# Raw-semaphore cross-attention and state-scan kernel: five-engine software pipeline over 32 batches, with setup folding, split-float32r scores and an unrolled scan

A Trainium2 kernel in raw Bass, reviewed for correctness before it was run.

## The reference

~~~python
import numpy as np
import jax
import jax.numpy as jnp
def _softmax(x, axis=-1):
    return jax.nn.softmax(x, axis=axis)
def _gelu(x):
    return jax.nn.gelu(x, approximate=True)
def _silu(x):
    return jax.nn.silu(x)
def _sigmoid(x):
    return jax.nn.sigmoid(x)
def _layernorm(x, axis=-1, eps=1e-05):
    m = jnp.mean(x, axis=axis, keepdims=True)
    v = jnp.var(x, axis=axis, keepdims=True)
    return (x - m) / jnp.sqrt(v + eps)
def _scatter_add(tgt, idx, src, axis=0):
    return tgt.at[idx].add(src)
def _segment_sum(src, seg, n):
    return jax.ops.segment_sum(src, seg, n)
kernel_name = 'mk_xattn_seq_d1_seqx_r4_bfd49b'
def setup_inputs(seed: int=0):
    np.random.seed(seed)
    _w = jnp.asarray
    def _rec_inputs():
        import jax
        import jax.numpy as jnp
        _rk = jax.random.key(seed)
        x = 7.22e-05 + 1 * jax.random.normal(jax.random.fold_in(_rk, 1), (32, 256, 256), jnp.float32)
        _lenS = 256 - jax.random.randint(jax.random.fold_in(_rk, 7), (32,), 0, max(1, 256 // 4) + 1, jnp.int32)
        _lenS2 = 256 - jax.random.randint(jax.random.fold_in(_rk, 8), (32,), 0, max(1, 256 // 4) + 1, jnp.int32)
        _ctx_1024P = jax.random.normal(jax.random.fold_in(_rk, 11), (32, 16, 256), jnp.float32)
        _ctx_1024c = jax.random.dirichlet(jax.random.fold_in(_rk, 511), 0.3 * jnp.ones((16,), jnp.float32), (32, 256))
        _ctx_1024t = jnp.einsum('bsk,bkd->bsd', _ctx_1024c, _ctx_1024P)
        _ctx_1024t = _ctx_1024t * jax.lax.rsqrt(jnp.mean(jnp.square(_ctx_1024t)) + 1e-12) * 0.953939
        ctx_1024 = 4.13588e-05 + 0.999923 * (_ctx_1024t + 0.3 * jax.random.normal(jax.random.fold_in(_rk, 611), (32, 256, 256), jnp.float32))
        itok_BxS2_4_31999 = jax.random.randint(jax.random.fold_in(_rk, 12), (32, 256), 4, 8000, jnp.int32)
        _ctxb_2048x64P = jax.random.normal(jax.random.fold_in(_rk, 13), (32, 16, 64), jnp.float32)
        _ctxb_2048x64c = jax.random.dirichlet(jax.random.fold_in(_rk, 513), 0.3 * jnp.ones((16,), jnp.float32), (32, 256))
        _ctxb_2048x64t = jnp.einsum('bsk,bkd->bsd', _ctxb_2048x64c, _ctxb_2048x64P)
        _ctxb_2048x64t = _ctxb_2048x64t * jax.lax.rsqrt(jnp.mean(jnp.square(_ctxb_2048x64t)) + 1e-12) * 0.953939
        ctxb_2048x64 = 0.50053 + 0.288505 * (_ctxb_2048x64t + 0.3 * jax.random.normal(jax.random.fold_in(_rk, 613), (32, 256, 64), jnp.float32))
        return (x, ctx_1024, itok_BxS2_4_31999, ctxb_2048x64)
    x, ctx_1024, itok_BxS2_4_31999, ctxb_2048x64 = _rec_inputs()
    def _L0_xattn_setup():
        import jax, jax.numpy as jnp
        import numpy as np
        BATCH, T, H, S, P, NH = (4, 512, 256, 64, 64, 8)
        HD = H // NH
        def _layernorm(x, g, b):
            mu = jnp.mean(x, axis=-1, keepdims=True)
            var = jnp.mean((x - mu) ** 2, axis=-1, keepdims=True)
            return (x - mu) * jax.lax.rsqrt(var + 1e-05) * g + b
        def _mha(q_in, kv_in, W_qkv, b_qkv, W_o, b_o):
            Wq, Wk, Wv = jnp.split(W_qkv, 3, axis=0)
            bq, bk, bv = jnp.split(b_qkv, 3, axis=0)
            def heads(x, W, b):
                y = x @ W.T + b
                return y.reshape(y.shape[0], y.shape[1], NH, HD).transpose(0, 2, 1, 3)
            q, k, v = (heads(q_in, Wq, bq), heads(kv_in, Wk, bk), heads(kv_in, Wv, bv))
            scores = jnp.einsum('bhqd,bhkd->bhqk', q, k) * (1.0 / np.sqrt(HD))
            attn = jax.nn.softmax(scores, axis=-1)
            out = jnp.einsum('bhqk,bhkd->bhqd', attn, v)
            out = out.transpose(0, 2, 1, 3).reshape(q_in.shape)
            return out @ W_o.T + b_o
        key = jax.random.key(seed)
        ks = jax.random.split(key, 16)
        sH = 1.0 / np.sqrt(H)
        d = {}
        d['builder_state'] = jax.random.normal(ks[0], (BATCH, T, H), jnp.float32)
        d['base_state'] = jax.random.normal(ks[1], (BATCH, T, H), jnp.float32)
        d['input_ids'] = jax.random.randint(ks[2], (BATCH, T), 0, 8000)
        d['program_probs'] = jax.random.uniform(ks[3], (BATCH, T, P), jnp.float32)
        d['A'] = jax.random.normal(ks[4], (S, S), jnp.float32) * (0.5 / np.sqrt(S))
        d['Bmat'] = jax.random.normal(ks[5], (H, S), jnp.float32) * sH
        d['Cmat'] = jax.random.normal(ks[6], (S, H), jnp.float32) * (1.0 / np.sqrt(S))
        d['W_in'] = jax.random.normal(ks[7], (H, H), jnp.float32) * sH
        d['b_in'] = jnp.zeros((H,), jnp.float32)
        d['W_qkv'] = jax.random.normal(ks[8], (3 * H, H), jnp.float32) * sH
        d['b_qkv'] = jnp.zeros((3 * H,), jnp.float32)
        d['W_o'] = jax.random.normal(ks[9], (H, H), jnp.float32) * sH
        d['b_o'] = jnp.zeros((H,), jnp.float32)
        d['W_prog'] = jax.random.normal(ks[10], (H, P), jnp.float32) * (1.0 / np.sqrt(P))
        d['b_prog'] = jnp.zeros((H,), jnp.float32)
        d['g1'] = jnp.ones((H,), jnp.float32)
        d['beta1'] = jnp.zeros((H,), jnp.float32)
        d['g2'] = jnp.ones((H,), jnp.float32)
        d['beta2'] = jnp.zeros((H,), jnp.float32)
        return d
    _L0_xattn_all = _L0_xattn_setup()
    _L0_xattn_in = {k: v for k, v in _L0_xattn_all.items() if k in ('A', 'Bmat', 'Cmat', 'W_in', 'b_in', 'W_qkv', 'b_qkv', 'W_o', 'b_o', 'W_prog', 'b_prog', 'g1', 'beta1', 'g2', 'beta2')}
    del _L0_xattn_all
    return {'x': x, 'ctx_1024': ctx_1024, 'itok_BxS2_4_31999': itok_BxS2_4_31999, 'ctxb_2048x64': ctxb_2048x64, 'L0_xattn_A': _L0_xattn_in['A'], 'L0_xattn_Bmat': _L0_xattn_in['Bmat'], 'L0_xattn_Cmat': _L0_xattn_in['Cmat'], 'L0_xattn_W_in': _L0_xattn_in['W_in'], 'L0_xattn_b_in': _L0_xattn_in['b_in'], 'L0_xattn_W_qkv': _L0_xattn_in['W_qkv'], 'L0_xattn_b_qkv': _L0_xattn_in['b_qkv'], 'L0_xattn_W_o': _L0_xattn_in['W_o'], 'L0_xattn_b_o': _L0_xattn_in['b_o'], 'L0_xattn_W_prog': _L0_xattn_in['W_prog'], 'L0_xattn_b_prog': _L0_xattn_in['b_prog'], 'L0_xattn_g1': _L0_xattn_in['g1'], 'L0_xattn_beta1': _L0_xattn_in['beta1'], 'L0_xattn_g2': _L0_xattn_in['g2'], 'L0_xattn_beta2': _L0_xattn_in['beta2']}
def reference(x, ctx_1024, itok_BxS2_4_31999, ctxb_2048x64, L0_xattn_A, L0_xattn_Bmat, L0_xattn_Cmat, L0_xattn_W_in, L0_xattn_b_in, L0_xattn_W_qkv, L0_xattn_b_qkv, L0_xattn_W_o, L0_xattn_b_o, L0_xattn_W_prog, L0_xattn_b_prog, L0_xattn_g1, L0_xattn_beta1, L0_xattn_g2, L0_xattn_beta2):
    import jax
    import jax.numpy as jnp
    def _L0_xattn_ref(builder_state, base_state, input_ids, program_probs, A, Bmat, Cmat, W_in, b_in, W_qkv, b_qkv, W_o, b_o, W_prog, b_prog, g1, beta1, g2, beta2):
        import jax, jax.numpy as jnp
        import numpy as np
        BATCH, T, H, S, P, NH = (4, 512, 256, 64, 64, 8)
        HD = H // NH
        def _layernorm(x, g, b):
            mu = jnp.mean(x, axis=-1, keepdims=True)
            var = jnp.mean((x - mu) ** 2, axis=-1, keepdims=True)
            return (x - mu) * jax.lax.rsqrt(var + 1e-05) * g + b
        def _mha(q_in, kv_in, W_qkv, b_qkv, W_o, b_o):
            Wq, Wk, Wv = jnp.split(W_qkv, 3, axis=0)
            bq, bk, bv = jnp.split(b_qkv, 3, axis=0)
            def heads(x, W, b):
                y = x @ W.T + b
                return y.reshape(y.shape[0], y.shape[1], NH, HD).transpose(0, 2, 1, 3)
            q, k, v = (heads(q_in, Wq, bq), heads(kv_in, Wk, bk), heads(kv_in, Wv, bv))
            scores = jnp.einsum('bhqd,bhkd->bhqk', q, k) * (1.0 / np.sqrt(HD))
            attn = jax.nn.softmax(scores, axis=-1)
            out = jnp.einsum('bhqk,bhkd->bhqd', attn, v)
            out = out.transpose(0, 2, 1, 3).reshape(q_in.shape)
            return out @ W_o.T + b_o
        residual = builder_state
        x = _layernorm(builder_state, g1, beta1)
        base_n = _layernorm(base_state, g1, beta1)
        x = residual + _mha(x, base_n, W_qkv, b_qkv, W_o, b_o)
        residual = x
        xn = _layernorm(x, g2, beta2)
        U = (xn @ W_in.T + b_in) @ Bmat
        def step(s, u_t):
            s = jax.nn.silu(s @ A.T) + u_t
            return (s, s)
        _, states = jax.lax.scan(step, jnp.zeros((builder_state.shape[0], S), U.dtype), U.transpose(1, 0, 2))
        ssm_out = jnp.einsum('tbs,sh->bth', states, Cmat)
        x = residual + ssm_out
        mod = program_probs.mean(axis=1) @ W_prog.T + b_prog
        return x + mod[:, None, :]
    x = _L0_xattn_ref(x, ctx_1024, itok_BxS2_4_31999, ctxb_2048x64, L0_xattn_A, L0_xattn_Bmat, L0_xattn_Cmat, L0_xattn_W_in, L0_xattn_b_in, L0_xattn_W_qkv, L0_xattn_b_qkv, L0_xattn_W_o, L0_xattn_b_o, L0_xattn_W_prog, L0_xattn_b_prog, L0_xattn_g1, L0_xattn_beta1, L0_xattn_g2, L0_xattn_beta2)
    return x
_drawn_inputs = setup_inputs
def setup_inputs(seed=0):
    import zlib
    import numpy as np
    out = dict(_drawn_inputs(seed))
    spreads = {'L0_xattn_b_in': (0.0, 0.1),
     'L0_xattn_b_qkv': (0.0, 0.1),
     'L0_xattn_b_o': (0.0, 0.1),
     'L0_xattn_b_prog': (0.0, 0.1),
     'L0_xattn_g1': (1.0, 0.2),
     'L0_xattn_beta1': (0.0, 0.1),
     'L0_xattn_g2': (1.0, 0.2),
     'L0_xattn_beta2': (0.0, 0.1)}
    factors = {}
    for name, (base, spread) in spreads.items():
        noise = np.random.default_rng([zlib.crc32(name.encode()), seed]).standard_normal(out[name].shape)
        drawn = base * np.exp(spread * noise) if base else spread * noise
        out[name] = jnp.asarray(drawn.astype(out[name].dtype))
    for name, factor in factors.items():
        out[name] = (out[name] * factor).astype(out[name].dtype)
    return out
~~~

## The kernel

A first version; none has passed the check yet.

The kernel runs the whole layer for 32 batches with hand-placed semaphores. Gains and biases are folded into the weights during setup. A slot pipeline then loads batch s+3, normalises s+2, projects s+1, attends s and finishes s-1, each engine in its own instruction stream. Scores use float32r with hi/lo parts of q and k stacked into a 128-row contraction, and the softmax shift enters the transposed logits as a rank-one matmul. The scan keeps y and u in one `yu` tensor, so a single matmul with `aT2` gives the next state, and a last pass multiplies by `c2` and adds the residual.

~~~python
from contextlib import ExitStack
import concourse.bass as bass
from concourse import mybir
F32 = mybir.dt.float32
F32R = mybir.dt.float32r
ALU = mybir.AluOpType
ACT = mybir.ActivationFunctionType
AX = mybir.AxisListType
P = 128
EPS = 1e-5
def xattn_seq_kernel(nc, x, ctx_in, itok, probs, A, Bmat, Cmat, W_in, b_in, W_qkv, b_qkv, W_o, b_o,
                     W_prog, b_prog, g1, beta1, g2, beta2, out):
    B, T, H = x.shape
    S = A.shape[0]
    PR = probs.shape[2]
    HD = 32
    NH = H // HD
    NG = H // P
    NJ = P // HD
    NC = T // P
    SCALE = float(HD) ** -0.5
    TQ = P // B
    SCAN_UNROLL = 15
    assert (T - 1) % SCAN_UNROLL == 0 and 2 * S == P
    stack = ExitStack()
    with stack:
        def sb(name, shape, dt=F32):
            return stack.enter_context(nc.sbuf_tensor(name, shape, dt))
        def sem(name):
            return stack.enter_context(nc.semaphore(name))
        def sem2(name):
            return [sem(f"{name}{i}") for i in range(2)]
        ident = sb("ident", [P, P])
        sel_head = sb("sel_head", [P, NH], F32R)
        ones_hd = sb("ones_hd", [P, HD])
        minus_half = sb("minus_half", [P, 4])
        wT = sb("wT", [P, NG, 3 * H])
        woT = sb("woT", [P, NG, H])
        wu_raw = sb("wu_raw", [P, NG, S])
        wu = sb("wu", [P, NG, S])
        aT2 = sb("aT2", [P, S])
        c2 = sb("c2", [P, H])
        wprogT = sb("wprogT", [PR, H])
        vecs = sb("vecs", [P, 5, NG])
        bqk_perm = sb("bqk_perm", [P, 4])
        bv_nat = sb("bv_nat", [P, NG])
        bqk = sb("bqk", [P, 4])
        bv = sb("bv", [P, NG])
        bu = sb("bu", [P, 1])
        bo = sb("bo", [P, H])
        sel_batch = sb("sel_batch", [P, B])
        prob_part = sb("prob_part", [P, PR])
        prob_meanT = sb("prob_meanT", [PR, B])
        mod_rows = sb("mod_rows", [B, H])
        x_in = sb("x_in", [P, 2, NC, H])
        c_in = sb("c_in", [P, 2, NC, H])
        stat1 = sb("stat1", [P, 4, 6])
        mv1 = sb("mv1", [P, 2, 4, 2])
        rstd1 = sb("rstd1", [P, 2, 4])
        xn = sb("xn", [P, 2, NC, H])
        cn = sb("cn", [P, 2, NC, H])
        xnT = sb("xnT", [P, NG, T])
        cnT = sb("cnT", [P, NG, T])
        qk32 = sb("qk32", [P, 2, NG, T])
        qk_hi = sb("qk_hi", [P, 2, NG, T], F32R)
        qk_lo = sb("qk_lo", [P, 2, NG, T], F32R)
        q_stack = [sb(f"q_stack{i}", [P, NJ, NG, T], F32R) for i in range(2)]
        k_stack = [sb(f"k_stack{i}", [P, NJ, NG, T], F32R) for i in range(2)]
        v_sb = sb("v_sb", [P, 2, NC, H])
        neg_max = sb("neg_max", [P, NC, NH])
        neg_maxT = sb("neg_maxT", [P, T], F32R)
        probs_exp = [sb(f"probs_exp{i}", [P, NC, NH, T]) for i in range(1)]
        rsum = sb("rsum", [P, NG, T])
        oT = rsum
        x1 = sb("x1", [P, NC, H])
        stat2 = sb("stat2", [P, 2, 6])
        mv2 = sb("mv2", [P, 2, 2])
        rstd2 = sb("rstd2", [P, 2])
        xn2 = sb("xn2", [P, NC, H])
        xn2T = sb("xn2T", [P, NG, T])
        mod_b = sb("mod_b", [P, 2, H])
        resid = sb("resid", [P, B, NC, H])
        spare = iter(range(B))
        def in_resid(rows, a, width):
            return resid[0:rows, next(spare)].rearrange("p c h -> p (c h)")[:, 0:a * width]\
                .rearrange("p (a w) -> p a w", a=a)
        wqkv_nat = resid[:, next(spare):next(spare) + 2].rearrange("p b c h -> p (b c) h")
        next(spare)
        wo_nat = in_resid(P, NG, H)
        win_nat = in_resid(P, NG, H)
        bmat = in_resid(P, NG, S)
        a_twice = in_resid(S, 1, P)
        wprog_nat = in_resid(P, NG, PR)
        bo_row = in_resid(P, 1, H)
        bprog_row = in_resid(B, 1, H)
        yu = sb("yu", [P, T, B])
        prob_in = probs_exp[0][:, :, :, :].rearrange("p c h q -> p (c h q)")[:, 0:T // TQ * PR]
        yu_stage = xn
        out_tile = x_in
        unit = [stack.enter_context(nc.psum_tensor(f"unit{i}", [P, NJ, T], F32)) for i in range(2)]
        bank = [stack.enter_context(nc.psum_tensor(f"bank{i}", [P, 2, T], F32)) for i in range(4)]
        bank_x, bank_c, bank_o, bank_sum = bank
        mod_dram = nc.dram_tensor("mod_scratch", [B, H], F32).ap()
        weights_in = sem("weights_in")
        probs_in = sem("probs_in")
        mod_out = sem("mod_out")
        consts_pool = sem("consts_pool")
        consts_dve = sem("consts_dve")
        set_t = sem("set_t")
        set_e = sem("set_e")
        xc_in = sem2("xc_in")
        mod_in = sem2("mod_in")
        stats1_done = sem("stats1_done")
        norm1_done = sem("norm1_done")
        resid_pre = sem("resid_pre")
        xT_psum = sem("xT_psum")
        cT_psum = sem("cT_psum")
        xT_done = sem("xT_done")
        cT_done = sem("cT_done")
        q_psum = sem("q_psum")
        k_psum = sem("k_psum")
        v_psum = sem("v_psum")
        q_done = sem("q_done")
        k_done = sem("k_done")
        v_done = sem("v_done")
        q_split = sem("q_split")
        k_split = sem("k_split")
        stack_in = sem2("stack_in")
        score_psum = sem("score_psum")
        max_done = sem("max_done")
        maxT_psum = sem("maxT_psum")
        maxT_done = sem("maxT_done")
        logit_psum = sem("logit_psum")
        exp_done = sem("exp_done")
        pv_psum = sem("pv_psum")
        rsum_done = sem("rsum_done")
        oT_done = sem("oT_done")
        y_psum = sem("y_psum")
        x1_done = sem("x1_done")
        stats2_done = sem("stats2_done")
        norm2_done = sem("norm2_done")
        resid_done = sem("resid_done")
        x2T_psum = sem("x2T_psum")
        x2T_done = sem("x2T_done")
        u_psum = sem("u_psum")
        u_done = sem("u_done")
        dve_stat1 = sem("dve_stat1")
        dve_stat2 = sem("dve_stat2")
        pool_eps1 = sem("pool_eps1")
        pool_pow1 = sem("pool_pow1")
        pool_eps2 = sem("pool_eps2")
        pool_pow2 = sem("pool_pow2")
        pool_hi = sem("pool_hi")
        z_ready = sem("z_ready")
        y_ready = sem("y_ready")
        stage_done = sem("stage_done")
        out_psum = sem("out_psum")
        out_done = sem("out_done")
        stored = sem2("stored")
        def wait(eng, s, value):
            if isinstance(value, int) and value <= 0:
                return
            eng.wait_ge(s, value)
        def wait_apart(eng, s, value):
            if isinstance(value, int) and value <= 0:
                return
            eng.wait_ge(s, value)
            if not isinstance(value, int):
                eng.wait_ge(consts_pool, 6)
        def slots(eng, one_slot):
            for s in range(-2, 3):
                one_slot(s, s // 2, s % 2)
            with eng.Fori(1, (B - 4) // 2) as i:
                one_slot(2 * i + 1, i, 1)
                one_slot(2 * i + 2, i + 1, 0)
            for s in range(B - 3, B + 1):
                one_slot(s, s // 2, s % 2)
        def has(s, lead):
            return not isinstance(s, int) or 0 <= s + lead < B
        block = stack.enter_context(nc.Block())
        @block.sync
        def _(sp):
            loads = [
                (wqkv_nat, W_qkv.rearrange("(r p) h -> p r h", p=P)),
                (wo_nat, W_o.rearrange("(r p) h -> p r h", p=P)),
                (win_nat, W_in.rearrange("(r p) h -> p r h", p=P)),
                (bmat, Bmat.rearrange("(r p) s -> p r s", p=P)),
                (a_twice[:, 0, 0:S], A), (a_twice[:, 0, S:P], A),
                (wprog_nat, W_prog.rearrange("(r p) s -> p r s", p=P)),
                (c2[0:S, :], Cmat), (c2[S:P, :], Cmat),
                (bo_row[:, 0], b_o.rearrange("(a h) -> a h", a=1).broadcast_to([P, H])),
                (bprog_row[:, 0], b_prog.rearrange("(a h) -> a h", a=1).broadcast_to([B, H])),
                (bv_nat[:], b_qkv[2 * H:3 * H].rearrange("(g p) -> p g", p=P)),
            ]
            for n, v in enumerate((g1, beta1, g2, beta2, b_in)):
                loads.append((vecs[:, n, :], v.rearrange("(g p) -> p g", p=P)))
            perm = b_qkv[0:2 * H].rearrange("(g j d) -> j d g", j=NJ, d=HD)
            for j in range(NJ):
                loads.append((bqk_perm[j:P:NJ, :], perm[j]))
            assert len(loads) == 21
            def load_xc(b, pair, parity):
                wait(sp, norm1_done, b - 1)
                wait(sp, resid_pre, b - 1)
                sp.dma_start(x_in[:, parity], x[b].rearrange("(c p) h -> p c h", p=P)
                             if isinstance(b, int) else
                             x[bass.ds(b, 1)].rearrange("a (c p) h -> p (a c) h", p=P)).then_inc(xc_in[parity], 16)
                sp.dma_start(c_in[:, parity], ctx_in[b].rearrange("(c p) h -> p c h", p=P)
                             if isinstance(b, int) else
                             ctx_in[bass.ds(b, 1)].rearrange("a (c p) h -> p (a c) h", p=P)).then_inc(xc_in[parity], 16)
            sp.dma_start(prob_in, probs.rearrange("b (k t) s -> (b k) (t s)", k=TQ)).then_inc(probs_in, 16)
            for dst, src in loads:
                sp.dma_start(dst, src, allow_slow_non_contiguous=True).then_inc(weights_in, 16)
            load_xc(0, 0, 0)
            sp.wait_ge(set_e, 12)
            sp.dma_start(mod_dram, mod_rows[:]).then_inc(mod_out, 16)
            sp.wait_ge(mod_out, 16)
            def one_slot(s, pair, parity):
                other = 1 - parity
                if has(s, 3):
                    load_xc(s + 3, pair + 1 + parity, other)
                if has(s, -1):
                    wait(sp, resid_done, s - 2)
                    sp.dma_start(mod_b[:, other, :],
                                 (mod_dram[s - 1:s] if isinstance(s, int) else mod_dram[bass.ds(s - 1, 1)])
                                 .broadcast_to([P, H])).then_inc(mod_in[other], 16)
                if has(s, 1):
                    wait(sp, logit_psum, 4 * s)
                    for n, (ready, dst) in enumerate(((q_split, q_stack), (k_split, k_stack))):
                        wait(sp, ready, s + 2)
                        for r in range(4):
                            lo = (r % 2) if n == 0 else (r // 2)
                            src = (qk_lo if lo else qk_hi)[:, n].bitcast(F32).rearrange("p g t -> p (g t)")
                            sp.dma_start(dst[other][HD * r:HD * r + HD].bitcast(F32)
                                         .rearrange("p j g t -> p j (g t)"), src).then_inc(stack_in[other], 16)
            slots(sp, one_slot)
            with sp.Fori(0, B // 2) as i:
                for parity in range(2):
                    sp.wait_ge(out_done, 2 * i + parity + 1)
                    sp.dma_start(out[bass.ds(2 * i + parity, 1)].rearrange("a (c p) h -> p (a c) h", p=P),
                                 out_tile[:, parity]).then_inc(stored[parity], 16)
            for parity in range(2):
                sp.wait_ge(stored[parity], 16 * (B // 2))
        @block.gpsimd
        def _(pool):
            pool.memset(ident[:], 0.0).then_inc(consts_pool, 1)
            pool.memset(sel_batch[:], 1.0 / T).then_inc(consts_pool, 1)
            pool.wait_ge(consts_pool, 2)
            pool.affine_select(out=ident[:], in_=ident[:], compare_op=ALU.not_equal, fill=1.0, base=0,
                               pattern=[[-1, P]], channel_multiplier=1).then_inc(consts_pool, 1)
            pool.affine_select(out=sel_batch[:], in_=sel_batch[:], compare_op=ALU.is_ge, fill=0.0, base=0,
                               pattern=[[-TQ, B]], channel_multiplier=1).then_inc(consts_pool, 1)
            pool.wait_ge(consts_pool, 4)
            pool.affine_select(out=sel_batch[:], in_=sel_batch[:], compare_op=ALU.is_ge, fill=0.0, base=TQ - 1,
                               pattern=[[TQ, B]], channel_multiplier=-1).then_inc(consts_pool, 1)
            pool.memset(minus_half[:], -0.5).then_inc(consts_pool, 1)
            pool.wait_ge(consts_pool, 6)
            pool.wait_ge(set_e, 13)
            def one_slot(s, pair, parity):
                other = 1 - parity
                if has(s, 2):
                    wait_apart(pool, stats1_done, s + 3)
                    pool.tensor_scalar(rstd1[:, parity], mv1[:, parity, :, 1], EPS, None, ALU.add)\
                        .then_inc(pool_eps1, 1)
                    wait(pool, pool_eps1, s + 3)
                    pool.tensor_tensor(rstd1[:, parity], rstd1[:, parity], minus_half[:], ALU.pow)\
                        .then_inc(pool_pow1, 1)
                    wait(pool, pool_pow1, s + 3)
                    wait(pool, xT_psum, s + 1)
                    wait_apart(pool, cT_psum, s + 1)
                    for n, (src, dst) in enumerate(((x_in, xn), (c_in, cn))):
                        for c in range(NC):
                            m = 2 * n + c
                            last = pool.tensor_scalar(dst[:, parity, c], src[:, parity, c],
                                                      mv1[:, parity, m, 0:1], rstd1[:, parity, m:m + 1],
                                                      ALU.subtract, ALU.mult)
                    last.then_inc(norm1_done, 1)
                    for c in range(NC):
                        dst = resid[:, s + 2, c] if isinstance(s, int) else resid[:, bass.ds(s + 2, 1), c]
                        a = x_in[:, parity, c]
                        bb = bo[:]
                        if not isinstance(s, int):
                            a = a.unsqueeze(1)
                            bb = bb.unsqueeze(1)
                        last = pool.tensor_tensor(dst, a, bb, ALU.add)
                    last.then_inc(resid_pre, 1)
                if has(s, -1):
                    wait_apart(pool, stats2_done, s)
                    pool.tensor_scalar(rstd2[:], mv2[:, :, 1], EPS, None, ALU.add).then_inc(pool_eps2, 1)
                    wait(pool, pool_eps2, s)
                    pool.tensor_tensor(rstd2[:], rstd2[:], minus_half[:, 0:2], ALU.pow).then_inc(pool_pow2, 1)
                    wait(pool, pool_pow2, s)
                    wait_apart(pool, x2T_psum, s - 1)
                    for c in range(NC):
                        last = pool.tensor_scalar(xn2[:, c], x1[:, c], mv2[:, c, 0:1], rstd2[:, c:c + 1],
                                                  ALU.subtract, ALU.mult)
                    last.then_inc(norm2_done, 1)
                if has(s, 1):
                    if has(s, 0):
                        wait(pool, stack_in[parity], 128 * (pair + 1))
                    for n, (ready, split) in enumerate(((q_done, q_split), (k_done, k_split))):
                        wait_apart(pool, ready, s + 2)
                        pool.tensor_copy(qk_hi[:, n], qk32[:, n]).then_inc(pool_hi, 1)
                        wait(pool, pool_hi, 2 * s + 3 + n)
                        pool.tensor_tensor(qk_lo[:, n], qk32[:, n], qk_hi[:, n].bitcast(F32), ALU.subtract)\
                            .then_inc(split, 1)
                if has(s, -1):
                    wait(pool, mod_in[other], 16 * (pair + parity))
                    for c in range(NC):
                        dst = resid[:, s - 1, c] if isinstance(s, int) else resid[:, bass.ds(s - 1, 1), c]
                        a, bb = x1[:, c], mod_b[:, other]
                        if not isinstance(s, int):
                            a, bb = a.unsqueeze(1), bb.unsqueeze(1)
                        last = pool.tensor_tensor(dst, a, bb, ALU.add)
                    last.then_inc(resid_done, 1)
            slots(pool, one_slot)
        @block.scalar
        def _(act):
            act.wait_ge(set_e, 13)
            def one_slot(s, pair, parity):
                other = 1 - parity
                if has(s, 1):
                    wait(act, xT_psum, s + 2)
                    wait(act, q_psum, s + 1)
                    act.activation(xnT[:], bank_x[:], ACT.Identity).then_inc(xT_done, 1)
                    wait(act, cT_psum, s + 2)
                    wait(act, v_psum, s + 1)
                    act.activation(cnT[:], bank_c[:], ACT.Identity).then_inc(cT_done, 1)
                    for n, (ready, split, done, bnk) in enumerate(((q_psum, q_split, q_done, bank_x),
                                                                   (k_psum, k_split, k_done, bank_c))):
                        wait(act, ready, s + 2)
                        wait(act, split, s + 1)
                        for g in range(NG):
                            last = act.activation(qk32[:, n, g], bnk[:, g], ACT.Identity,
                                                  bias=bqk[:, 2 * n + g:2 * n + g + 1])
                        last.then_inc(done, 1)
                    wait(act, v_psum, s + 2)
                    wait(act, pv_psum, s)
                    act.activation(v_sb[:, other], bank_c[:], ACT.Identity).then_inc(v_done, 1)
                for n in range(4):
                    g, c = divmod(n, 2)
                    if has(s, 0):
                        wait(act, logit_psum, 4 * s + n + 1)
                        if n == 0:
                            wait(act, pv_psum, s)
                        act.activation(probs_exp[0][:, c, NJ * g:NJ * g + NJ], unit[n % 2][:], ACT.Exp,
                                       scale=SCALE).then_inc(exp_done, 1)
                    if n == 0 and has(s, -1):
                        wait(act, x2T_psum, s)
                        wait(act, u_psum, s - 1)
                        act.activation(xn2T[:], bank_x[:], ACT.Identity).then_inc(x2T_done, 1)
                    if n == 2 and has(s, -1):
                        wait(act, u_psum, s)
                        dst = yu[S:P, :, s - 1:s] if isinstance(s, int) else yu[S:P, :, bass.ds(s - 1, 1)]
                        act.activation(dst, bank_c[S:P, 0, :].unsqueeze(2), ACT.Identity,
                                       bias=bu[S:P, :]).then_inc(u_done, 1)
            slots(act, one_slot)
            with act.Fori(0, (T - 1) // SCAN_UNROLL) as i:
                for j in range(SCAN_UNROLL):
                    act.wait_ge(z_ready, SCAN_UNROLL * i + j + 1)
                    act.activation(yu[0:S, bass.ds(SCAN_UNROLL * i + j + 1, 1), :],
                                   bank[j % 3][0:S, 0:1, 0:B], ACT.Silu).then_inc(y_ready, 1)
        @block.vector
        def _(dve):
            dve.memset(ones_hd[:], 1.0).then_inc(consts_dve, 1)
            dve.memset(rsum[:], 0.0).then_inc(consts_dve, 1)
            dve.memset(yu[0:S, 0:1, :], 0.0).then_inc(y_ready, 1)
            dve.wait_ge(consts_dve, 2)
            dve.tensor_copy(neg_maxT[:], rsum[:, 0]).then_inc(consts_dve, 1)
            dve.wait_ge(consts_pool, 3)
            dve.tensor_copy(sel_head[:], ident[:, 0:NH]).then_inc(consts_dve, 1)
            dve.wait_ge(probs_in, 16)
            dve.tensor_reduce(prob_part[:], prob_in.rearrange("p (t s) -> p s t", s=PR), AX.X, ALU.add)\
                .then_inc(consts_dve, 1)
            dve.wait_ge(weights_in, 16 * 21)
            for r in range(6):
                dve.wait_ge(set_t, r // 2 + 1)
                src = (unit[0], unit[1], bank_x)[r // 2]
                flat = (src[:].rearrange("p a b -> p (a b)"))[:, 256 * (r % 2):256 * (r % 2) + 256]
                flat = flat.rearrange("p (k c) -> p k c", k=NG)
                dst = wT[:, :, P * r:P * r + P]
                if r < 4:
                    for k in range(NG):
                        ins = dve.tensor_copy(dst[:, k].rearrange("p (d j) -> p d j", j=NJ),
                                              flat[:, k].rearrange("p (j d) -> p d j", j=NJ))
                else:
                    ins = dve.tensor_copy(dst, flat)
                ins.then_inc(set_e, 1)
            dve.wait_ge(set_t, 4)
            for r in range(NG):
                ins = dve.tensor_copy(woT[:, :, P * r:P * r + P],
                                      bank_c[:, r].rearrange("p (k c) -> p k c", k=NG))
            ins.then_inc(set_e, 1)
            dve.wait_ge(set_t, 5)
            dve.tensor_copy(wprogT[:], bank_o[0:PR, 0, :])
            dve.tensor_copy(aT2[:], bank_o[:, 1, 0:S])
            dve.tensor_copy(wu_raw[:], bank_sum[:, 0, 0:NG * S].rearrange("p (k s) -> p k s", k=NG))
            dve.tensor_copy(prob_meanT[:], bank_sum[0:PR, 1, 0:B]).then_inc(set_e, 1)
            dve.wait_ge(set_t, 6)
            dve.tensor_tensor(bqk[:], bank_x[:, 0, 0:4], bqk_perm[:], ALU.add).then_inc(set_e, 1)
            dve.tensor_tensor(bv[:], bank_x[:, 0, 4:6], bv_nat[:], ALU.add).then_inc(set_e, 1)
            dve.tensor_copy(bu[S:P, :], bank_x[S:P, 0, 8:9]).then_inc(set_e, 1)
            dve.wait_ge(set_t, 7)
            dve.tensor_tensor(mod_rows[:], bank_o[0:B, 0, :], bprog_row[:, 0], ALU.add).then_inc(set_e, 1)
            dve.wait_ge(set_t, 8)
            dve.tensor_tensor(bo[:], bank_c[:, 0], bo_row[:, 0], ALU.add).then_inc(set_e, 1)
            for k in range(NG):
                dve.tensor_scalar(wT[:, k], wT[:, k], vecs[:, 0, k:k + 1], None, ALU.mult)
                ins = dve.tensor_scalar(wu[:, k], wu_raw[:, k], vecs[:, 2, k:k + 1], None, ALU.mult)
            ins.then_inc(set_e, 1)
            def one_slot(s, pair, parity):
                other = 1 - parity
                if has(s, -1):
                    wait(dve, pv_psum, s)
                    wait(dve, y_psum, s - 1)
                    dve.reciprocal(rsum[:], bank_sum[:]).then_inc(rsum_done, 1)
                    wait(dve, rsum_done, s)
                    dve.tensor_tensor(oT[:], bank_o[:], rsum[:], ALU.mult).then_inc(oT_done, 1)
                if has(s, 0):
                    for n in range(4):
                        g, c = divmod(n, 2)
                        wait(dve, score_psum, 4 * s + n + 1)
                        if n == 0:
                            wait(dve, maxT_psum, s)
                        dve.tensor_reduce(neg_max[:, c, NJ * g:NJ * g + NJ], unit[n % 2][:], AX.X, ALU.max,
                                          negate=True).then_inc(max_done, 1)
                    wait(dve, maxT_psum, s + 1)
                    wait(dve, logit_psum, 4 * s)
                    dve.tensor_copy(neg_maxT[0:NH, :], bank_sum[0:NH, 0, :]).then_inc(maxT_done, 1)
                if has(s, -1):
                    wait(dve, y_psum, s)
                    wait(dve, resid_done, s - 1)
                    wait(dve, norm2_done, s - 1)
                    wait(dve, resid_pre, s)
                    if isinstance(s, int):
                        dve.tensor_tensor(x1[:], bank_x[:], resid[:, s - 1], ALU.add).then_inc(x1_done, 1)
                    else:
                        dve.tensor_tensor(x1[:].unsqueeze(1), bank_x[:].unsqueeze(1), resid[:, bass.ds(s - 1, 1)], ALU.add)\
                            .then_inc(x1_done, 1)
                    wait(dve, x1_done, s)
                    for c in range(NC):
                        last = dve.bn_stats(stat2[:, c], x1[:, c])
                    last.then_inc(dve_stat2, 1)
                    wait_apart(dve, dve_stat2, s)
                    for c in range(NC):
                        last = dve.bn_aggr(mv2[:, c], stat2[:, c])
                    last.then_inc(stats2_done, 1)
                if has(s, 2):
                    wait(dve, xc_in[parity], 32 * (pair + 2))
                    wait(dve, norm1_done, s + 1)
                    for n, src in enumerate((x_in, c_in)):
                        for c in range(NC):
                            last = dve.bn_stats(stat1[:, 2 * n + c], src[:, parity, c])
                    last.then_inc(dve_stat1, 1)
                    wait_apart(dve, dve_stat1, s + 3)
                    for m in range(4):
                        last = dve.bn_aggr(mv1[:, parity, m], stat1[:, m])
                    last.then_inc(stats1_done, 1)
            slots(dve, one_slot)
            def stage(b, parity):
                for c in range(NC):
                    last = dve.tensor_copy(yu_stage[:, parity, c, 0:P], yu[:, P * c:P * c + P, bass.ds(b, 1)]
                                           .rearrange("p t a -> p (t a)"))
                last.then_inc(stage_done, 1)
            dve.wait_ge(y_ready, T)
            stage_first = [0, 1]
            for b in stage_first:
                for c in range(NC):
                    last = dve.tensor_copy(yu_stage[:, b, c, 0:P], yu[:, P * c:P * c + P, b])
                last.then_inc(stage_done, 1)
            def finish(i, parity, first, last_pair):
                b = 2 * i + parity
                dve.wait_ge(out_psum, b + 1)
                if not first:
                    dve.wait_ge(stored[parity], 16 * i)
                r = resid[:, b] if isinstance(b, int) else resid[:, bass.ds(b, 1)]
                o, ps = out_tile[:, parity], bank[parity][:]
                if not isinstance(b, int):
                    o, ps = o.unsqueeze(1), ps.unsqueeze(1)
                dve.tensor_tensor(o, ps, r, ALU.add).then_inc(out_done, 1)
                if not last_pair:
                    stage(b + 2, parity)
            for parity in range(2):
                finish(0, parity, True, False)
            with dve.Fori(1, B // 2 - 1) as i:
                for parity in range(2):
                    finish(i, parity, False, False)
            for parity in range(2):
                finish(B // 2 - 1, parity, False, True)
        @block.tensor
        def _(pe):
            pe.wait_ge(consts_pool, 3)
            pe.wait_ge(weights_in, 16 * 21)
            for r in range(6):
                dst = (unit[0], unit[1], bank_x)[r // 2][:].rearrange("p a b -> p (a b)")
                for k in range(NG):
                    c = 256 * (r % 2) + P * k
                    last = pe.transpose(dst[:, c:c + P], wqkv_nat[:, r, P * k:P * k + P], ident[:])
                if r % 2:
                    last.then_inc(set_t, 1)
            for r in range(NG):
                for k in range(NG):
                    last = pe.transpose(bank_c[:, r, P * k:P * k + P], wo_nat[:, r, P * k:P * k + P], ident[:])
            last.then_inc(set_t, 1)
            for r in range(NG):
                pe.transpose(bank_o[0:PR, 0, P * r:P * r + P], wprog_nat[:, r], ident[:])
            pe.transpose(bank_o[:, 1, 0:S], a_twice[:, 0], ident[0:S, 0:S])
            for k in range(NG):
                for m in range(NG):
                    pe.matmul(bank_sum[:, 0, S * k:S * k + S], win_nat[:, m, P * k:P * k + P], bmat[:, m],
                              start=(m == 0), stop=(m == NG - 1))
            pe.wait_ge(consts_dve, 5)
            pe.wait_ge(consts_pool, 5)
            pe.matmul(bank_sum[0:PR, 1, 0:B], prob_part[:], sel_batch[:], start=True, stop=True).then_inc(set_t, 1)
            pe.wait_ge(set_e, 8)
            for r in range(6):
                for k in range(NG):
                    pe.matmul(bank_x[:, 0, r:r + 1], wT[:, k, P * r:P * r + P], vecs[:, 1, k:k + 1],
                              start=(k == 0), stop=(k == NG - 1))
            for k in range(NG):
                pe.matmul(bank_x[S:P, 0, 8:9], wu_raw[:, k], vecs[:, 3, k:k + 1], start=(k == 0), stop=False)
            for m in range(NG):
                last = pe.matmul(bank_x[S:P, 0, 8:9], bmat[:, m], vecs[:, 4, m:m + 1], start=False, stop=(m == NG - 1))
            last.then_inc(set_t, 1)
            pe.matmul(bank_o[0:B, 0, :], prob_meanT[:], wprogT[:], start=True, stop=True).then_inc(set_t, 1)
            pe.wait_ge(set_e, 10)
            for k in range(NG):
                last = pe.matmul(bank_c[:, 0], bv[:, k:k + 1].broadcast_to([P, P]), woT[:, k],
                                 start=(k == 0), stop=(k == NG - 1))
            last.then_inc(set_t, 1)
            pe.wait_ge(set_e, 14)
            pe.wait_ge(consts_dve, 4)
            def transposes(src, other, dst):
                for c in range(NC):
                    for k in range(NG):
                        last = pe.transpose(dst[:, k, P * c:P * c + P], src[:, other, c, P * k:P * k + P], ident[:])
                return last
            def project(n, bnk, src):
                for g in range(NG):
                    for k in range(NG):
                        last = pe.matmul(bnk[:, g], wT[:, k, H * n + P * g:H * n + P * g + P], src[:, k],
                                         start=(k == 0), stop=(k == NG - 1))
                return last
            def one_slot(s, pair, parity):
                other = 1 - parity
                def scores(n):
                    g, c = divmod(n, 2)
                    if n < 2:
                        wait(pe, exp_done, 4 * s - 1 + n)
                    else:
                        wait(pe, max_done, 4 * s + n - 1)
                    for j in range(NJ):
                        last = pe.matmul(unit[n % 2][:, j], q_stack[parity][:, j, g, P * c:P * c + P],
                                         k_stack[parity][:, j, g], start=True, stop=True)
                    last.then_inc(score_psum, 1)
                def logits(n):
                    g, c = divmod(n, 2)
                    if n < 2:
                        wait(pe, max_done, 4 * s + n + 3)
                    else:
                        wait(pe, exp_done, 4 * s + n - 1)
                    for j in range(NJ):
                        pe.matmul(unit[n % 2][:, j], k_stack[parity][:, j, g, P * c:P * c + P],
                                  q_stack[parity][:, j, g], start=True, stop=False)
                        if n == 0 and j == 0:
                            wait(pe, maxT_done, s + 1)
                        last = pe.matmul(unit[n % 2][:, j], sel_head[:, NJ * g + j:NJ * g + j + 1].broadcast_to([P, P]),
                                         neg_maxT[:],
                                         start=False, stop=True)
                    last.then_inc(logit_psum, 1)
                def values(n):
                    g, c = divmod(n, 2)
                    wait(pe, exp_done, 4 * s + n + 1)
                    if n == 0:
                        wait(pe, v_done, s + 1)
                        wait(pe, oT_done, s)
                    for bnk in (bank_o, bank_sum):
                        for j in range(NJ):
                            h = NJ * g + j
                            w = v_sb[:, parity, c, HD * h:HD * h + HD] if bnk is bank_o else ones_hd[:]
                            last = pe.matmul(bnk[HD * j:HD * j + HD, g], w, probs_exp[0][:, c, h],
                                             start=(c == 0), stop=(c == NC - 1), tile_position=(0, HD * j))
                    if n == 3:
                        last.then_inc(pv_psum, 1)
                if has(s, 0):
                    wait(pe, stack_in[parity], 128 * (pair + 1))
                    scores(0)
                    scores(1)
                if has(s, 1):
                    wait(pe, norm1_done, s + 2)
                    wait(pe, x2T_done, s - 1)
                    transposes(xn, other, bank_x).then_inc(xT_psum, 1)
                    wait(pe, u_done, s - 1)
                    transposes(cn, other, bank_c).then_inc(cT_psum, 1)
                    wait(pe, xT_done, s + 2)
                    project(0, bank_x, xnT).then_inc(q_psum, 1)
                if has(s, 0):
                    scores(2)
                if has(s, 1):
                    wait(pe, cT_done, s + 2)
                    project(1, bank_c, cnT).then_inc(k_psum, 1)
                if has(s, 0):
                    scores(3)
                if has(s, -1):
                    wait(pe, oT_done, s)
                    if has(s, 1):
                        wait(pe, q_done, s + 2)
                    for c in range(NC):
                        for g in range(NG):
                            last = pe.matmul(bank_x[:, c], oT[:, g, P * c:P * c + P], woT[:, g],
                                             start=(g == 0), stop=(g == NG - 1))
                    last.then_inc(y_psum, 1)
                if has(s, 1):
                    wait(pe, k_done, s + 2)
                    for c in range(NC):
                        for k in range(NG):
                            last = pe.matmul(bank_c[:, c], cnT[:, k, P * c:P * c + P], wT[:, k, 2 * H:3 * H],
                                             start=(k == 0), stop=(k == NG - 1))
                    last.then_inc(v_psum, 1)
                if has(s, 0):
                    wait(pe, max_done, 4 * s + 4)
                    wait(pe, rsum_done, s)
                    for c in range(NC):
                        last = pe.transpose(bank_sum[0:NH, 0, P * c:P * c + P], neg_max[:, c], ident[:])
                    last.then_inc(maxT_psum, 1)
                    logits(0)
                    logits(1)
                if has(s, -1):
                    wait(pe, norm2_done, s)
                    wait(pe, x1_done, s)
                    for c in range(NC):
                        for k in range(NG):
                            last = pe.transpose(bank_x[:, k, P * c:P * c + P], xn2[:, c, P * k:P * k + P], ident[:])
                    last.then_inc(x2T_psum, 1)
                if has(s, 0):
                    values(0)
                    logits(2)
                    values(1)
                if has(s, -1):
                    wait(pe, x2T_done, s)
                    if has(s, 1):
                        wait(pe, v_done, s + 2)
                    for k in range(NG):
                        last = pe.matmul(bank_c[S:P, 0, :], wu[:, k], xn2T[:, k], start=(k == 0), stop=(k == NG - 1))
                    last.then_inc(u_psum, 1)
                if has(s, 0):
                    logits(3)
                    values(2)
                    values(3)
            slots(pe, one_slot)
            pe.wait_ge(u_done, B)
            with pe.Fori(0, (T - 1) // SCAN_UNROLL) as i:
                for j in range(SCAN_UNROLL):
                    pe.wait_ge(y_ready, SCAN_UNROLL * i + j + 1)
                    pe.matmul(bank[j % 3][0:S, 0:1, 0:B], aT2[:], yu[:, bass.ds(SCAN_UNROLL * i + j, 1), :],
                              start=True, stop=True).then_inc(z_ready, 1)
            def project_out(i, parity, first):
                b = 2 * i + parity
                pe.wait_ge(stage_done, b + 1)
                if not first:
                    pe.wait_ge(out_done, b - 1)
                for c in range(NC):
                    last = pe.matmul(bank[parity][:, c], yu_stage[:, parity, c, 0:P], c2[:], start=True, stop=True)
                last.then_inc(out_psum, 1)
            for parity in range(2):
                project_out(0, parity, True)
            with pe.Fori(1, B // 2) as i:
                for parity in range(2):
                    project_out(i, parity, False)
_INS = ["x", "ctx_1024", "itok_BxS2_4_31999", "ctxb_2048x64", "L0_xattn_A", "L0_xattn_Bmat", "L0_xattn_Cmat",
        "L0_xattn_W_in", "L0_xattn_b_in", "L0_xattn_W_qkv", "L0_xattn_b_qkv", "L0_xattn_W_o", "L0_xattn_b_o",
        "L0_xattn_W_prog", "L0_xattn_b_prog", "L0_xattn_g1", "L0_xattn_beta1", "L0_xattn_g2", "L0_xattn_beta2"]
def kernel(**inputs):
    import numpy as np
    import concourse.bacc as bacc
    from concourse import mybir as mb
    from concourse.bass_utils import run_bass_kernel_spmd
    nc = bacc.Bacc("TRN2", target_bir_lowering=False, num_devices=1)
    arrays, args = {}, []
    for name in _INS:
        a = np.ascontiguousarray(inputs[name])
        arrays[f"in_{name}"] = a
        args.append(nc.dram_tensor(f"in_{name}", a.shape, mb.dt.from_np(a.dtype), kind="ExternalInput").ap())
    out = nc.dram_tensor("out_0", inputs["x"].shape, mb.dt.float32, kind="ExternalOutput").ap()
    xattn_seq_kernel(nc, *args, out)
    result = run_bass_kernel_spmd(nc, [arrays], core_ids=[0])
    return result.results[0]["out_0"]
~~~

## The check

The check is the build for the chip, then a run in the instruction-level simulator with its race detector on. The run must end, and the outputs must be finite and agree with the reference within bounds. The ways it can end:

A. it passes
B. a data race: two accesses to the same memory (SBUF, PSUM or DRAM) that nothing orders, a PSUM bank conflict among them
C. a semaphore race: a wait that different increments can meet, or an increment or clear that is not ordered with a wait and can change what the wait sees
D. deadlock or hang: instructions wait on each other for ever, whether the build finds the cycle, the simulator stops, or the run times out
E. NaN or inf turns up in an output or on the way
F. wrong values: finite, but they differ from the reference by more than the check allows
G. a read of memory that was never written or still holds another tile's data, or an access out of bounds
H. the build refuses the kernel: no space, an operand or instruction that the hardware rules do not allow, or a check of the builder such as low-precision accumulation
I. the chip stops the program with an error

## The review, before the run

**Space.** The SBUF tensors sum to 210,772 bytes per partition, against about 212,992 usable, which is tight but fits. PSUM is two 2-bank `unit` tensors plus four single banks, exactly 8.

**Setup.** `set_t` reaches 8 and `set_e` reaches 14, and every wait matches. `weights_in` is waited on only at its full 16*21. The `resid` overlays are dead before Pool writes there, because Pool waits for `set_e` 13.

**Slot counts.**
- The loop covers s = 3..28, with heads -2..2 and tails 29..32.
- `xc_in` 32*(pair+2), `stack_in` 128*(pair+1), `mod_in` 16*(pair+parity) and `pool_hi` 2*s+3+n all agree with the increments.
- Each DMA semaphore is waited on only at full totals, and same-parity reuse is gated by a consumer.

**Steady-state buffers.**
- `unit`: gated by `max_done` and `exp_done`.
- `probs_exp` and `v_sb`: gated by `pv_psum`.
- `qk_hi` and `qk_lo`: gated by `stack_in`.
- `q_stack` and `k_stack`: gated by `logit_psum >= 4*s`.
- `bank_sum`: gated by `rsum_done`, then `maxT_done`.
- `bank_o`: gated by `oT_done`.
- `x1`: gated by `resid_done` and `norm2_done`.

**Deadlock.** Following PE, ACT, DVE, Pool and SP through one slot, each wait points to an earlier instruction of the same slot or to an earlier slot. No cycle was found.

**Scan and tail.** 255 = 15*17 steps. `y_ready` starts at 1 from DVE and ends at 256. The three banks rotate consistently, and the `stored`, `out_done` and `stage_done` counts agree.

**Numerics.** The head permutation (d j) matches `bqk_perm` and the stack DMA order. The hi/lo products cover all four terms, and the v bias passes through `bo`. Rows of `neg_maxT` above 8 are zeroed. Accumulation groups in one bank and quadrant never interleave.

**Least trusted: `bank_c` at the pipeline head.** In steady state PE fills it in this order: cn transposes, k, v, u. The ACT read of v is protected by `wait(pe, v_done, s + 2)`, but that line sits under `has(s, -1)`, just before the u matmul. The next slot's cn transposes wait only for `u_done >= s - 1`.

Slot by slot:
- Slot -1: PE writes v of batch 0 to `bank_c`. ACT reads it with `act.activation(v_sb[:, other], bank_c[:], ...)`, which brings `v_done` to 1. No u matmul runs, so PE does not wait for `v_done`.
- Slot 0: before `transposes(cn, other, bank_c)`, PE's `wait(pe, u_done, s - 1)` has value -1, so `wait` returns without emitting anything.

The other PE waits before that write do not help:
- `stack_in[0] >= 128` follows `k_split`, which follows ACT's `k_done`. The v activation comes after the k activation on ACT, so it is not covered.
- `norm1_done >= 2` depends on no ACT instruction.
- The `exp_done` waits have values -1 and 0, and `x2T_done` has -1, so all are skipped.
- `xT_done >= 2` would imply that ACT passed the v read, but PE waits for it only after the cn transposes.
- `v_done >= 1` is waited on only in `values(0)`, later still.

So ACT's read of `bank_c` for v(0) and PE's write of cn(1) to the same bank have no ordering edge. The stack DMAs probably make the read finish first in time, but a detector that follows semaphores reports a PSUM write-after-read race. A scheduling overlap would also be a bank collision, as the Trainium skill's PSUM page describes for TensorE writes against ScalarE reads.

Slot 1 is safe. `values(0)` of slot 0 waits for `exp_done >= 1`, and that exp follows the v(1) read on ACT. The tail is safe because `x2T_done` follows the earlier u read.

**Smaller doubts.**
- `stat1` is rewritten in slot -1 after the slot -2 `bn_aggr` read, ordered only by DVE program order.
- The stack DMA pairs [128,512] with [32,4,512].
- Float32r operands arrive through bitcast DMAs.
- `"p t a -> p (t a)"` merges a unit dimension.

Chances: A 13%, B 66%, C 3%, D 3%, E 1%, F 3%, G 2%, H 8%, I 1%.

Forecast: B.

## The result

The version failed with a data race.

~~~text
RaceCondition: Single-core race (core 0)
WRITE(stat1) without proper synchronization with prior op READ(stat1) which is DVE instruction #36, but this WRITE is only synchronized with DVE instructions through #35.
Prior Instruction I-1151 : DVE BNStatsAggregate wait:S[dve_stat1]>=1 out=[dt.float32@mv1_set:[[16, 128], [1, 2]]] in=[dt.float32@stat1_set:[[24, 128], [1, 6]]] 
Current Instruction I-1156 : DVE BNStats wait:S[xc_in1]>=32 out=[dt.float32@stat1_set:[[24, 128], [1, 6]]] in=[dt.float32@x_in_set+512:[[1024, 128], [1, 256]]] 
~~~

## The repair

A later version passed the same check. Against the failing version:

~~~diff
--- before.py
+++ after.py
@@ -166,7 +166,7 @@
                 return
             eng.wait_ge(s, value)
             if not isinstance(value, int):
-                eng.wait_ge(consts_pool, 6)
+                eng.nop(nofuse=True)
         def slots(eng, one_slot):
             for s in range(-2, 3):
                 one_slot(s, s // 2, s % 2)
@@ -259,6 +259,7 @@
                 other = 1 - parity
                 if has(s, 2):
                     wait_apart(pool, stats1_done, s + 3)
+                    wait_apart(pool, norm1_done, s + 1)
                     pool.tensor_scalar(rstd1[:, parity], mv1[:, parity, :, 1], EPS, None, ALU.add)\
                         .then_inc(pool_eps1, 1)
                     wait(pool, pool_eps1, s + 3)
@@ -285,6 +286,7 @@
                     last.then_inc(resid_pre, 1)
                 if has(s, -1):
                     wait_apart(pool, stats2_done, s)
+                    wait_apart(pool, norm2_done, s - 1)
                     pool.tensor_scalar(rstd2[:], mv2[:, :, 1], EPS, None, ALU.add).then_inc(pool_eps2, 1)
                     wait(pool, pool_eps2, s)
                     pool.tensor_tensor(rstd2[:], rstd2[:], minus_half[:, 0:2], ALU.pow).then_inc(pool_pow2, 1)
@@ -446,6 +448,7 @@
                     last.then_inc(stats2_done, 1)
                 if has(s, 2):
                     wait(dve, xc_in[parity], 32 * (pair + 2))
+                    wait(dve, stats1_done, s + 2)
                     wait(dve, norm1_done, s + 1)
                     for n, src in enumerate((x_in, c_in)):
                         for c in range(NC):
@@ -461,6 +464,7 @@
                     last = dve.tensor_copy(yu_stage[:, parity, c, 0:P], yu[:, P * c:P * c + P, bass.ds(b, 1)]
                                            .rearrange("p t a -> p (t a)"))
                 last.then_inc(stage_done, 1)
+            dve.wait_ge(resid_done, B)
             dve.wait_ge(y_ready, T)
             stage_first = [0, 1]
             for b in stage_first:
@@ -587,8 +591,10 @@
                     scores(1)
                 if has(s, 1):
                     wait(pe, norm1_done, s + 2)
+                    wait(pe, q_done, s + 1)
                     wait(pe, x2T_done, s - 1)
                     transposes(xn, other, bank_x).then_inc(xT_psum, 1)
+                    wait(pe, v_done, s + 1)
                     wait(pe, u_done, s - 1)
                     transposes(cn, other, bank_c).then_inc(cT_psum, 1)
                     wait(pe, xT_done, s + 2)
@@ -604,6 +610,8 @@
                     wait(pe, oT_done, s)
                     if has(s, 1):
                         wait(pe, q_done, s + 2)
+                    else:
+                        wait(pe, x2T_done, s - 1)
                     for c in range(NC):
                         for g in range(NG):
                             last = pe.matmul(bank_x[:, c], oT[:, g, P * c:P * c + P], woT[:, g],
@@ -639,6 +647,8 @@
                     wait(pe, x2T_done, s)
                     if has(s, 1):
                         wait(pe, v_done, s + 2)
+                    else:
+                        wait(pe, u_done, s - 1)
                     for k in range(NG):
                         last = pe.matmul(bank_c[S:P, 0, :], wu[:, k], xn2T[:, k], start=(k == 0), stop=(k == NG - 1))
                     last.then_inc(u_psum, 1)
~~~

## Which parts matter

Each of these was run through the same check:

- the repair without its part at lines 169 to 169 (from `eng.wait_ge(consts_pool, 6)`) of the failing version: passed the check
- the repair without its part at lines 262 to 262 (from `pool.tensor_scalar(rstd1[:, parity], mv1[:, parity, :, 1], EPS, None, `) of the failing version: passed the check
- the repair without its part at lines 607 to 642 (from `for c in range(NC):`) of the failing version: passed the check
- only the part of the repair at lines 288 to 449 (from `pool.tensor_scalar(rstd2[:], mv2[:, :, 1], EPS, None, ALU.add).then_in`) of the failing version: failed with a data race ("PsumBankConflict: PSUM bank conflict (core 0): PE WRITE(bank1) and the earlier Activation READ(bank1) both use PSUM bank 5, partitions 0-31, and nothing orders them: the earlier instruction is Activation instruction #7 and engine PE is only synchronized with Activation instructions through #6. Two engines may not access one 2048-byte PSUM bank within the same 32-partition quadrant at the same time, reads included and whether or not their bytes overlap (here partitions 0-127 on Activation and 0-127 on PE): the bank is one single-ported RAM per partition a")
- the repair without its part at lines 464 to 464 (from `dve.wait_ge(y_ready, T)`) of the failing version: failed with a data race ("RaceCondition: Single-core race (core 0) / READ(resid) without proper synchronization with prior op WRITE(resid) which is Pool instruction #586, but this READ is only synchronized with Pool instructions through #585. / Prior Instruction I-661 :  PL TensorTensor wait:S[mod_in1]>=256 out=[dt.float32@resid_set+15872:[[16384, 128], [1, 256]]] in=[dt.float32@x1_set:[[512, 128], [1, 256]], dt.float32@mod_b_set+256:[[512, 128], [1, 256]]] op=AluOpType.add ")
- the repair without its part at lines 590 to 592 (from `wait(pe, x2T_done, s - 1)`) of the failing version: failed with a data race ("PsumBankConflict: PSUM bank conflict (core 0): PE WRITE(bank1) and the earlier Activation READ(bank1) both use PSUM bank 5, partitions 0-31, and nothing orders them: the earlier instruction is Activation instruction #7 and engine PE is only synchronized with Activation instructions through #6. Two engines may not access one 2048-byte PSUM bank within the same 32-partition quadrant at the same time, reads included and whether or not their bytes overlap (here partitions 0-127 on Activation and 0-127 on PE): the bank is one single-ported RAM per partition a")

## Why

**The reported race.** `stat1` has one buffer, written by `dve.bn_stats(stat1[:, 2 * n + c], src[:, parity, c])` and read by `dve.bn_aggr(mv1[:, parity, m], stat1[:, m])`. Write-then-read is ordered by `dve_stat1`. Nothing in the block orders the reads before the next slot's rewrite.

The tool's numbers count out. DVE issues 31 instructions in setup:
- 3 memsets, 2 copies and 1 reduce: 6.
- `wT` copies, 4*2 + 2: 10.
- `woT`: 2.
- The four copies under `set_t` 5: 4.
- `bqk`, `bv`, `bu`: 3.
- `mod_rows` and `bo`: 2.
- The scaling loop: 4.

In slot -2 the four `bn_stats` are #32 to #35, and the first `bn_aggr` is #36. The wait for `dve_stat1 >= 1` proves #35 complete, hence "only synchronized with DVE instructions through #35".

In slot -1, `has(s, -1)` and `has(s, 0)` are false, so DVE goes straight to the next `bn_stats`. Its waits are `xc_in[1] >= 32`, from a load, and `norm1_done >= s + 1 = 0`, which `wait` drops. The write to `stat1[:, 0]` therefore has no edge from #36. `x_in_set+512` in the message is parity 1.

By the code, only slot -1 is open. From slot 0, `score_psum` leads back through `stack_in` and `q_split` to Pool, which has already waited for `stats1_done >= s + 2`.

**The cure.** `wait(dve, stats1_done, s + 2)` waits in slot -1 for the completion of slot -2's last `bn_aggr`. This is a true ordering edge. With only the part that holds this line and `wait_apart(pool, norm2_done, s - 1)`, the `stat1` report is gone and a second race appears.

**Second race.** ACT's seven activations in slot -1 are `xnT`, `cnT`, two for q, two for k, then `v_sb`. The message says Activation #7, with PE synchronized through #6. So PE knows that k was evacuated, but not v of batch 0, when it writes cn of batch 1 into `bank_c` (`bank1`). `wait(pe, v_done, s + 1)` supplies that edge. Removing its hunk, which also adds `wait(pe, q_done, s + 1)`, brings the conflict back. By the code `q_done` is already implied at slot 0 by `stack_in`; it was not run apart.

**Third race.** Without `dve.wait_ge(resid_done, B)` the tool reports `resid_set+15872`. That is 31*512, Pool's c = 0 write for batch 31 in slot 32. DVE waits there only for `resid_done >= s - 1 = 31`, so the 32nd increment was never waited for before `finish` reads `resid[:, b]`.

**Not needed for the check.** The `nop` in place of `consts_pool`, the Pool wait on `norm1_done`, and the pair of `else` waits on PE (taken out together, as one part) each came out singly with a pass. The Pool wait on `norm2_done` was not run apart from the `stats1_done` line. The runs and the code point to the three waits on `stats1_done`, `v_done` and `resid_done` as what the check needs; that set was not run alone.

## On a chip

Harm from the `stat1` race is not shown: the Trainium skill's VectorE page measures stale same-engine reads after writes, not this write after read, and here three other DVE instructions stand between each read and its rewrite. The `bank_c` race would, if the accesses overlapped, be the bank collision of the PSUM page, with error 1004 and wrong data in the ACT read; by the code, PE's write also waits for the k split and the stack DMAs that follow `k_done`, which take time but do not follow the v read, so whether they ever overlap is not shown.

## The review in hindsight

The letter was right, and the `bank_c` argument was confirmed exactly by the partial repair: Activation #7 unordered, PE synchronized through #6. It was not the first failure, though. That was the line filed under "Smaller doubts": "`stat1` is rewritten in slot -1 after the slot -2 `bn_aggr` read, ordered only by DVE program order". The fact was correct but ranked as minor. The code itself waits on `dve_stat1` between two DVE instructions, a sign that program order alone is not taken as an edge here. With `has(s, 0)` false and the `norm1_done` wait dropped, slot -1 holds no wait that orders the two, and its accesses come earlier than those on `bank_c`.

The third race was missed. "the `stored`, `out_done` and `stage_done` counts agree" checked the counters that `finish` uses, but not the writer of its operand `resid[:, b]`. Setting DVE's highest wait, `resid_done >= 31`, against Pool's 32 increments would have shown it.

## What to carry to other kernels

In a software pipeline built on semaphores, work out the first and last slots with real numbers: a wait whose value is zero or less disappears, as does one inside a block whose `has` is false, and any edge that the steady state gets through it goes too. For every single-buffered scratch tensor, look for a wait from its last reader to its next writer, even when both are on the same engine, because here the check did not accept program order between two DVE instructions. After a loop, compare the highest value waited for with the total of the increments before reading what the loop wrote.
